# A change to a kernel

A Trainium2 kernel in raw Bass. Each change is traced through the code before it is run; then its result is given, and at the end why.

## The inputs

The reference program's inputs, by name, type and shape:

~~~text
x: float32 [6250, 256]
src: int32 [106250]
dst: int32 [106250]
L0_gnn_Wq1: float32 [64, 256]
L0_gnn_bq1: float32 [64]
L0_gnn_Wk1: float32 [64, 256]
L0_gnn_bk1: float32 [64]
L0_gnn_Wv1: float32 [64, 256]
L0_gnn_bv1: float32 [64]
L0_gnn_Ws1: float32 [64, 256]
L0_gnn_bs1: float32 [64]
L0_gnn_Wq2: float32 [64, 64]
L0_gnn_bq2: float32 [64]
L0_gnn_Wk2: float32 [64, 64]
L0_gnn_bk2: float32 [64]
L0_gnn_Wv2: float32 [64, 64]
L0_gnn_bv2: float32 [64]
L0_gnn_Ws2: float32 [64, 64]
L0_gnn_bs2: float32 [64]
L0_gnn_Wo: float32 [256, 64]
L0_gnn_bo: float32 [256]
L0_ffn_Wr: float32 [256, 8]
L0_ffn_br: float32 [8]
L0_ffn_W1: float32 [8, 256, 256]
L0_ffn_b1: float32 [8, 256]
L0_ffn_g1: float32 [8, 256]
L0_ffn_be1: float32 [8, 256]
L0_ffn_m1: float32 [8, 256]
L0_ffn_v1: float32 [8, 256]
L0_ffn_W2: float32 [8, 256, 256]
L0_ffn_b2: float32 [8, 256]
L0_ffn_g2: float32 [8, 256]
L0_ffn_be2: float32 [8, 256]
L0_ffn_m2: float32 [8, 256]
L0_ffn_v2: float32 [8, 256]
L0_ffn_Wo: float32 [8, 256, 256]
L0_ffn_bo: float32 [8, 256]
~~~

## The kernel

This version passes the check below. Parts that the changes do not touch are left out, as marked.

~~~python
from contextlib import ExitStack
import numpy as np
import concourse.bass as bass
from concourse import mybir
F32 = mybir.dt.float32
F32R = mybir.dt.float32r
BF16 = mybir.dt.bfloat16
I32 = mybir.dt.int32
ALU = mybir.AluOpType
ACT = mybir.ActivationFunctionType
AX = mybir.AxisListType
ts = bass.ts
P = 128
N, E, D = 6250, 106250, 256
HEADS, CH = 4, 16
HC = HEADS * CH
EXPERTS, HID = 8, 256
EXPERT_LAYERS = ("W1", "W2", "Wo")
KC = D // P
LN_EPS, BN_EPS, DEN_EPS = 1e-5, 1e-3, 1e-16
NT = -(-N // P)
NP = NT * P
GROUP = 7
NG = NT // GROUP
assert NG * GROUP == NT and NG % 2 == 1
STREAMS = 2
STEP = 512
TPB = STEP // P
UNROLL = 4
BLOCKS = -(-E // (STREAMS * STEP * UNROLL)) * UNROLL
STEPS = BLOCKS // UNROLL
EARLY = 1
HALF = BLOCKS * STEP
EP = STREAMS * HALF
ROW = HC + 2 * HEADS
DEN, MAX = HC, HC + HEADS
SCOLS = 128
SROWS = -(-E // SCOLS)
NEG = -3.0e38
SKIP = float(1 << 22)
Q0, K0, S0 = 0, HC, 3 * HC
PROJ = 4 * HC
HTOK = GROUP * P // 2
GTOK = GROUP * P
assert STEPS - 2 == len(EXPERT_LAYERS) * EXPERTS
def each_group(eng, body):
    body(0)
    with eng.Fori(1, NG) as g:
# ... lines 49 to 52 left out
class Steps:
    def __init__(self, eng, done, at=0):
        self.eng, self.done, self.at = eng, done, at
    def __call__(self, instruction):
        self.at = self.at + 1
        instruction.then_inc(self.done, 1)
        self.eng.wait_ge(self.done, self.at)
def build(nc, d):
    kv_t = nc.dram_tensor("kv_table", [NP, 2 * HC], F32, kind="Internal").ap()
    q_t = nc.dram_tensor("q_table", [NP, HC], F32, kind="Internal").ap()
    qz_t = nc.dram_tensor("q_at_starts", [EP, HC], F32, kind="Internal").ap()
    sum_t = nc.dram_tensor("running_sums", [EP, ROW], F32, kind="Internal").ap()
    mask_t = nc.dram_tensor("masks", [STREAMS, BLOCKS, 2 * STEP], BF16, kind="Internal").ap()
    qz_blocks = qz_t.rearrange("(b j p s) c -> b p j (s c)", j=TPB, p=P, s=STREAMS)
    sum_blocks = sum_t.rearrange("(b j p s) c -> b p j (s c)", j=TPB, p=P, s=STREAMS)
    kv_nodes = kv_t.rearrange("(i p) c -> p i c", p=P)
    q_nodes = q_t.rearrange("(i p) c -> p i c", p=P)
    with ExitStack() as whole:
        def keep(name, shape, dt=F32):
            return whole.enter_context(nc.sbuf_tensor(name, shape, dt))
# ... lines 73 to 76 left out
        start_row = keep("start_row", [P, NT], I32)
        end_row = keep("end_row", [P, NT], I32)
        span_bias = keep("span_bias", [P, NT])
        present = keep("present", [P, NT])
        cut_ix = keep("cut_ix", [16, 1], I32)
        cut_q = keep("cut_q", [16, HC])
        eps = keep("eps", [P, 1])
        skip = keep("skip", [P, NT, HC])
        edges = whole.enter_context(ExitStack())
        ix = edges.enter_context(nc.sbuf_tensor("ix", [P, BLOCKS, TPB * STREAMS], I32, side="right"))
        ix_in = whole.enter_context(nc.semaphore("ix_in"))
        kv_in = [whole.enter_context(nc.semaphore(f"kv_in{u}")) for u in range(UNROLL)]
        kv = edges.enter_context(nc.sbuf_tensor("kv", [P, UNROLL, TPB, STREAMS * 2 * HC], F32, side="right"))
        proj = first.enter_context(nc.sbuf_tensor("proj", [P, NT, PROJ], F32))
        def scatter_q(pool, done, g):
            for i in range(GROUP * g, GROUP * (g + 1)):
                pool.indirect_dma_start(qz_t, bass.IndirectOffsetOnAxis(start_row[:, i:i + 1], 0),
                                        proj[:, i, Q0:Q0 + HC], None,
                                        bounds_check=EP - 1, oob_is_err=False).then_inc(done, 16)
        def gather_cut(pool, stored, got):
            pool.wait_ge(stored, 16 * 2 * NG)
            pool.indirect_dma_start(cut_q[:, :], None, q_t, bass.IndirectOffsetOnAxis(cut_ix[:, :], 0),
                                    bounds_check=NP - 1, oob_is_err=False).then_inc(got, 16)
        def store_cut(sp, done, got, cut_done):
            sp.wait_ge(got, 16)
            sp.wait_ge(done, 16 * NT)
            sp.dma_start(qz_t[1:2, :], cut_q[0:1, :]).then_inc(cut_done, 16)
            sp.wait_ge(cut_done, 16)
        def gather_block(pool, b):
            for j in range(TPB):
                for s in range(STREAMS):
                    n = STREAMS * j + s
                    pool.indirect_dma_start(kv[:, b % UNROLL, j, 2 * HC * s:2 * HC * (s + 1)], None, kv_t,
                                            bass.IndirectOffsetOnAxis(ix[:, b, n:n + 1], 0)).then_inc(kv_in[b % UNROLL], 16)
# ... lines 111 to 121 stand in the diff
            step(step.eng.tensor_tensor(var, mean, mean, ALU.mult))
            step(step.eng.scalar_tensor_tensor(var, var, D / 4.0, stat[:, :, 2], ALU.mult, ALU.add))
            step(step.eng.tensor_tensor(var, var, stat[:, :, 5], ALU.add))
            step(step.eng.tensor_scalar(var, var, 1.0 / D, None, ALU.mult))
            step(step.eng.tensor_tensor(mean, stat[:, :, 1], stat[:, :, 4], ALU.add))
            step(step.eng.tensor_scalar(mean, mean, 0.5, None, ALU.mult))
        with ExitStack() as phase:
            def sb(name, shape, dt=F32):
                return phase.enter_context(nc.sbuf_tensor(name, shape, dt))
            def pb(name):
# ... lines 132 to 139 stand in the diff
            stat = sb("stat", [P, NT, 6])
            node_i = sb("node_i", [P, NT], I32)
            node = sb("node", [P, NT])
            samples_i = sb("samples_i", [P, SROWS], I32)
            samples = sb("samples", [P, SROWS])
            signs = sb("signs", [P, GROUP, SROWS], BF16)
            below = sb("below", [P, GROUP, SCOLS], BF16)
            half_less = sb("half_less", [P, NT])
            balance = sb("balance", [P, NT])
            found = sb("found", [P, NT])
            chunk_no = sb("chunk_no", [P, NT])
            chunk_ix = sb("chunk_ix", [P, NT], I32)
            chunk = sb("chunk", [P, NT, SCOLS], I32)
            start = sb("start", [P, NT + 1])
# ... lines 154 to 159 stand in the diff
            dst_b = sb("dst_b", [BLOCKS, STREAMS, STEP], I32)
            prev_b = sb("prev_b", [BLOCKS, STREAMS, STEP], I32)
            mask_b = sb("mask_b", [BLOCKS, STREAMS, 2, STEP], BF16)
            w1t = sb("w1t", [P, KC, PROJ])
            b1 = sb("b1", [P, PROJ])
            mean_less = sb("mean_less", [P, NT])
            xh = sb("xh", [P, 2, D])
            xT = sb("xT", [P, 2, KC, P])
            psT = [pb(f"psT{i}") for i in range(2)]
            psP = [pb(f"psP{i}") for i in range(4)]
            psN = pb("psN")
# ... lines 171 to 180 stand in the diff
            xhat_ready, turned, xT_ready, product, projected = (sem(n) for n in (
                "xhat_ready", "turned", "xT_ready", "product", "projected"))
            stored, scattered, cut_got, cut_done = (sem(n) for n in ("stored", "scattered", "cut_got", "cut_done"))
            samples_ready, counted, chunks, normed, row_step = (sem(n) for n in (
                "samples_ready", "counted", "chunks", "normed", "row_step"))
            block = phase.enter_context(nc.Block(no_gpsimd_drain=True))
            @block.sync
            def _(sp):
# ... lines 189 to 191 left out
                sp.dma_start(x_sb[:, :, :], d["x"].rearrange("(i p) c -> p i c", p=P)).then_inc(x_in, 16)
# ... lines 193 to 197 left out
                for m in range(FILLS):
                    if m >= len(filled):
                        sp.wait_ge(filled[m % len(filled)], 16 * (m // len(filled)))
                    if m == 2:
                        sp.wait_ge(masks_made, 1)
# ... lines 203 to 209 stand in the diff
            def _(pool):
                pool.iota(node_i[:, :], pattern=[[P, NT]], base=0, channel_multiplier=1).then_inc(numbered, 1)
                pool.memset(zeros[:, :], 0.0).then_inc(zeroed, 1)
                for m, v in ((identity, 0.0), (shift, 0.0), (wrap, 0.0), (head_sum, CH ** -0.5), (pick, 0.0)):
                    pool.memset(m[:, :], v).then_inc(made, 1)
                pool.wait_ge(made, 5)
                pool.affine_select(out=identity[:, :], in_=identity[:, :], compare_op=ALU.not_equal, fill=1.0,
                                   base=0, pattern=[[-1, P]], channel_multiplier=1).then_inc(constants, 1)
                pool.affine_select(out=shift[:, :], in_=shift[:, :], compare_op=ALU.not_equal, fill=1.0,
                                   base=-1, pattern=[[-1, P]], channel_multiplier=1).then_inc(constants, 1)
                pool.memset(wrap[0:1, P - 1:P], 1.0).then_inc(constants, 1)
                pool.affine_select(out=pick[:, :], in_=pick[:, :], compare_op=ALU.not_equal, fill=1.0,
                                   base=0, pattern=[[-CH, STREAMS * HEADS]], channel_multiplier=1).then_inc(constants, 1)
                blocks = head_sum[:, :].rearrange("p (j c) -> p j c", c=CH)
                pool.affine_select(out=blocks, in_=blocks, compare_op=ALU.is_ge, fill=0.0, base=0,
                                   pattern=[[-CH, P // CH], [0, CH]], channel_multiplier=1).then_inc(made, 1)
# ... lines 226 to 238 stand in the diff
                                                bounds_check=SROWS - 1, oob_is_err=False).then_inc(chunk_in[g], 16)
                for g in range(NG):
# ... lines 241 to 249 stand in the diff
                gather_cut(pool, stored, cut_got)
                pool.wait_ge(ix_in, 16)
                gather_early(pool)
            @block.scalar
            def _(act):
                act.wait_ge(samples_ready, 1)
                def group(g):
                    for u in range(GROUP):
                        t = GROUP * g + u
                        wait_past(act, counted, t - GROUP + 1)
                        act.activation(signs[:, u, :], samples[:, :], ACT.Sign, bias=half_less[:, ts(t, 1)], scale=-1.0,
                                       accum_out=balance[:, ts(t, 1)]).then_inc(counted, 1)
                each_group(act, group)
# ... lines 263 to 266 left out
                def group(g):
                    for k in range(GROUP + 1):
                        if k < GROUP:
                            t = GROUP * g + k
                            wait_past(act, turned, t if k == 0 else t - 1)
                            act.activation(xh[:, k % 2, :], x_sb[:, t, :], ACT.Identity, bias=mean_less[:, ts(t, 1)],
                                           scale=rstd[:, ts(t, 1)]).then_inc(xhat_ready, 1)
                        if k >= 1:
                            u, t = k - 1, GROUP * g + k - 1
                            act.wait_ge(turned, t + 1)
                            wait_past(act, product, t if u == 0 else t - 1)
                            act.activation(xT[:, u % 2, :, :].rearrange("p k n -> p (k n)"), psT[u % 2][:, 0:D],
                                           ACT.Copy).then_inc(xT_ready, 1)
                each_group(act, group)
            @block.tensor
# ... lines 282 to 289 stand in the diff
                            pe.wait_ge(xT_ready, t if k == 0 else t - 1)
                            for c in range(KC):
                                ins = pe.transpose(psT[k % 2][:, P * c:P * (c + 1)], xh[:, k % 2, P * c:P * (c + 1)], identity[:, :])
                            ins.then_inc(turned, 1)
                        if k >= 1:
                            u, t = k - 1, GROUP * g + k - 1
                            pe.wait_ge(xT_ready, t + 1)
                            before = 4 if u >= 4 else GROUP - 4 if u < 3 else GROUP
                            wait_past(pe, projected, t - before + 1)
                            for c in range(KC):
# ... lines 300 to 312 stand in the diff
                dve.memset(eps[:, :], LN_EPS).then_inc(eps_set, 1)
                step = Steps(dve, dve_step)
                dve.wait_ge(numbered, 1)
                step(dve.tensor_copy(node[:, :], node_i[:, :]))
                dve.wait_ge(samples_in, 16)
                step(dve.tensor_copy(samples[:, :], samples_i[:, :]))
                step(dve.tensor_scalar(half_less[:, :], node[:, :], -0.5, None, ALU.add))
                dve.sem_inc(samples_ready, 1)
                dve.wait_ge(edges_in, 32)
                step(dve.tensor_tensor(mask_b[:, :, 0, :], dst_b[:, :, :], prev_b[:, :, :], ALU.is_equal))
# ... lines 323 to 337 stand in the diff
                dve.sem_inc(normed, 1)
                dve.wait_ge(w_in, 32)
                def add_bias(g):
                    for k in range(GROUP):
                        t = GROUP * g + k
                        dve.wait_ge(product, t + 1)
                        dve.tensor_tensor(proj[:, t, :], psP[k % 4][:, 0:PROJ], b1[:, :], ALU.add).then_inc(projected, 1)
                def search(g):
                    of = ts(g, GROUP)
                    step_row = Steps(dve, row_step, 2 * g)
                    dve.wait_ge(chunks, g + 1)
# ... lines 349 to 360 stand in the diff
                dve.wait_ge(shifted, 1)
                step(dve.tensor_copy(nxt[:, :], psN[:, 0:NT]))
                first = start[:, 0:NT]
                step(dve.tensor_tensor(present[:, :], nxt[:, :], first, ALU.is_gt))
                step(dve.tensor_scalar(t0[:, :], first, float(HALF), 1.0 - 2 * HALF, ALU.is_ge, ALU.mult))
                step(dve.scalar_tensor_tensor(t0[:, :], first, 2.0, t0[:, :], ALU.mult, ALU.add))
# ... lines 367 to 379 stand in the diff
        q_in = [edge_sem(f"q_in{u}") for u in range(UNROLL)]
        mask_in = [edge_sem(f"mask_in{u}") for u in range(UNROLL)]
        rows_out = [edge_sem(f"rows_out{i}") for i in range(2)]
        cleared, kq_turned, v_turned, out_turned = (edge_sem(n) for n in ("cleared", "kq_turned", "v_turned", "out_turned"))
        q_held, kq_ready, logits_ready, carried, top_ready = (edge_sem(n) for n in (
            "q_held", "kq_ready", "logits_ready", "carried", "top_ready"))
# ... lines 386 to 388 left out
        def edge_phase(layer):
            with ExitStack() as phase:
                def sb(name, shape, dt=F32):
                    return phase.enter_context(nc.sbuf_tensor(f"{name}_{layer}", shape, dt))
                def pb(name):
                    return phase.enter_context(nc.psum_tensor(f"{name}_{layer}", [P, STEP], F32))
# ... lines 395 to 400 left out
                before = sb("before", [P, STEP])
# ... lines 402 to 417 left out
                def each_step(eng, body):
                    for i in range(past, past + peeled):
                        body(i)
                    with eng.Fori(past + peeled, past + STEPS) as i:
# ... lines 422 to 464 left out
                def _(pe):
                    def turn_kq(b, u, i):
# ... lines 467 to 470 left out
                        for j in range(TPB):
                            pe.transpose(kT[u % 2][:, P * j:P * (j + 1)], kv[:, u, j, 0::2], identity[:, :])
                            ins = pe.transpose(qT[:, P * j:P * (j + 1)], qz[:, u, j, :], identity[:, :])
                        ins.then_inc(kq_turned, 1)
# ... lines 475 to 479 left out
                    def turn_v(b, u, i):
                        wait_past(pe, weighted, b)
                        for j in range(TPB):
                            ins = pe.transpose(vT[:, P * j:P * (j + 1)], kv[:, u, j, 1::2], identity[:, :])
                        ins.then_inc(v_turned, 1)
                    def turn_results(b, u, i):
# ... lines 486 to 488 left out
                        for j in range(TPB):
                            of = slice(P * j, P * (j + 1))
                            pe.transpose(outT[:, of], run_v[:, u, of], identity[:, :])
                            pe.matmul(restT[:, 0, j, :], run_d[:, u, of], pick[:, :], start=True, stop=True)
                            ins = pe.matmul(restT[:, 1, j, :], top[:, u, of], pick[:, :],
                                            start=True, stop=True)
                        ins.then_inc(out_turned, 1)
                    each_block(pe, [turn_kq, logits, turn_v, turn_results])
                @block.vector
                def _(dve):
# ... lines 499 to 503 left out
                    if layer == 1:
                        dve.sem_inc(w_parted, 1)
# ... lines 506 to 509 left out
                    def hold_q(b, u, i):
# ... lines 511 to 514 left out
                        dve.tensor_tensor_scan(held_q[:, h, :], mask[:, u, 0, :], qT[:, :],
                                               held_q[:, 1 - h, STEP - 1:STEP], ALU.mult, ALU.add).then_inc(q_held, 1)
                        dve.wait_ge(q_held, b + 1)
                        wait_past(dve, logits_ready, b - 1)
                        dve.tensor_tensor(kq[:, h, :], kT[h][:, :], held_q[:, h, :], ALU.mult).then_inc(kq_ready, 1)
                    def maximum(b, u, i):
# ... lines 521 to 523 left out
                        dve.tensor_tensor(before[:, 0:1], top[:, (u - 1) % U, STEP - 1:STEP], mask[:, u, 1, 0:1],
                                          ALU.add).then_inc(carried, 1)
                        dve.wait_ge(carried, b + 1)
                        dve.wait_ge(logits_ready, b + 1)
                        dve.tensor_tensor_scan(before[:, 1:STEP], logit[:, 0:STEP - 1], mask[:, u, 1, 1:STEP],
                                               before[:, 0:1], ALU.max, ALU.add).then_inc(grown, 1)
# ... lines 530 to 534 left out
                    def sums(b, u, i):
# ... lines 536 to 538 left out
                        dve.tensor_tensor(wv[:, h, :], vT[:, :], ex[:, h, :], ALU.mult).then_inc(weighted, 1)
                        wait_past(dve, out_turned, b - U + 1)
                        wait_past(dve, d_summed, b)
                        dve.tensor_tensor_scan(run_d[:, u, :], keep_ex[:, :], ex[:, h, :],
                                               run_d[:, (u - 1) % U, STEP - 1:STEP], ALU.mult, ALU.add).then_inc(d_summed, 1)
                        dve.wait_ge(weighted, b + 1)
                        wait_past(dve, v_summed, b)
                        dve.tensor_tensor_scan(run_v[:, u, :], keep_ex[:, :], wv[:, h, :],
                                               run_v[:, (u - 1) % U, STEP - 1:STEP], ALU.mult, ALU.add).then_inc(v_summed, 1)
# ... lines 548 to 584 left out
        class NodeResults:
# ... lines 586 to 596 left out
            def distances(self, dve, step, of, fin):
                step(dve.tensor_tensor(self.mb[:, :, :], span_bias[:, of].unsqueeze(2).to_broadcast(all4),
                                       self.cut[:, MAX:MAX + HEADS].unsqueeze(1).to_broadcast(all4), ALU.add))
# ... lines 600 to 602 left out
            def sum_parts(self, dve, step, of, fin):
                step(dve.tensor_tensor(self.den[:, :, :], fin[:, :, DEN:DEN + HEADS], self.wx[:, :, 0, :], ALU.mult))
                step(dve.tensor_tensor(self.part[:, :, :], self.cut[:, DEN:DEN + HEADS].unsqueeze(1).to_broadcast(all4),
                                       self.wx[:, :, 1, :], ALU.mult))
                step(dve.scalar_tensor_tensor(self.den[:, :, :].rearrange("p i h -> p (i h)"), self.den[:, :, :].rearrange("p i h -> p (i h)"),
                                              DEN_EPS, self.part[:, :, :].rearrange("p i h -> p (i h)"), ALU.add, ALU.add))
                step(dve.reciprocal(self.den[:, :, :], self.den[:, :, :]))
                step(dve.tensor_tensor(self.den[:, :, :], self.den[:, :, :], present[:, of].unsqueeze(2).to_broadcast(all4), ALU.mult))
                step(dve.tensor_tensor(self.wx[:, :, :, :], self.wx[:, :, :, :], self.den[:, :, :].unsqueeze(2).to_broadcast([P, GROUP, 2, HEADS]), ALU.mult))
                step(dve.tensor_tensor(by_head(self.h[:, :, :]), by_head(fin[:, :, 0:HC]),
                                       self.wx[:, :, 0, :].unsqueeze(3).to_broadcast(all64), ALU.mult))
                step(dve.tensor_tensor(by_head(self.ov[:, :, :]), self.wx[:, :, 1, :].unsqueeze(3).to_broadcast(all64),
                                       self.cut[:, 0:HC].rearrange("p (h c) -> p h c", c=CH).unsqueeze(1).to_broadcast(all64), ALU.mult))
            def finish(self, dve, step, skip_path):
                step(dve.tensor_tensor(self.h[:, :, :], self.h[:, :, :], self.ov[:, :, :], ALU.add))
                step(dve.tensor_tensor(self.ov[:, :, :], self.h[:, :, :], skip_path, ALU.add))
# ... lines 619 to 622 left out
        def node_phase():
            with ExitStack() as phase:
                def sb(name, shape, dt=F32):
                    return phase.enter_context(nc.sbuf_tensor(f"{name}_n", shape, dt))
                def pb(name):
                    return phase.enter_context(nc.psum_tensor(f"{name}_n", [P, 512], F32))
                def sem(name):
                    return whole.enter_context(nc.semaphore(f"{name}_n"))
                G = GROUP
                AHEAD = 3
                fin = sb("fin", [P, NT, ROW])
# ... lines 634 to 638 left out
                fin_in = [sem(f"fin_in{g}") for g in range(NG)]
                w_in, cut_in, fins, weights_wanted, weights_ready, comb = (sem(n) for n in (
                    "w_in", "cut_in", "fins", "weights_wanted", "weights_ready", "comb"))
                ones, combined, turned, hT_ready, product, projected, skipped = (sem(n) for n in (
                    "ones", "combined", "turned", "hT_ready", "product", "projected", "skipped"))
                stored, scattered, cut_got, cut_done = (sem(n) for n in ("stored", "scattered", "cut_got", "cut_done"))
                block = phase.enter_context(nc.Block(no_gpsimd_drain=True))
                QUADS = (slice(0, 4), slice(4, G))
                def pair(n):
                    return slice(2 * n, min(2 * n + 2, G))
# ... lines 649 to 651 left out
                def _(sp):
                    sp.dma_start(res.cut[:, :], sum_t[2 * (HALF - 1)].partition_broadcast(P)).then_inc(cut_in, 16)
                    sp.dma_start(w_sb[:, :], d["proj2"]).then_inc(w_in, 16)
                    store_tables(sp, projected, 4, stored)
                    store_cut(sp, scattered, cut_got, cut_done)
                @block.gpsimd
                def _(pool):
# ... lines 659 to 663 left out
                    def announce(g):
                        pool.wait_ge(fin_in[g], 16 * G)
                        pool.sem_inc(fins, 1)
# ... lines 667 to 670 left out
                    for g in range(NG):
                        if g + AHEAD < NG:
                            gather(g + AHEAD)
                        if g + AHEAD - 1 < NG:
                            announce(g + AHEAD - 1)
                        pool.wait_ge(projected, 4 * (g + 1))
                        scatter_q(pool, scattered, g)
                    gather_cut(pool, stored, cut_got)
                    gather_early(pool)
                @block.tensor
                def _(pe):
                    pe.wait_ge(w_in, 16)
                    pe.wait_ge(ones, 1)
                    def group(g):
                        pe.wait_ge(combined, g + 1)
                        for n, tiles in enumerate(QUADS):
                            for k, u in enumerate(range(tiles.start, tiles.stop)):
                                ins = pe.matmul(psT[n][0:HC, P * k:P * (k + 1)], res.h[:, u, :], identity[:, :],
                                                start=True, stop=True)
                            ins.then_inc(turned, 1)
                        pe.wait_ge(hT_ready, 2 * g + 2)
                        for n in range(4):
                            wait_past(pe, skipped, 4 * g + n - 3)
                            for k, u in enumerate(range(pair(n).start, pair(n).stop)):
                                ins = pe.matmul(psP[n][:, PROJ * k:PROJ * (k + 1)], hT[:, P * u:P * (u + 1)], w_sb[:, :],
                                                start=True, stop=True)
                            ins.then_inc(product, 1)
                    each_group(pe, group)
                @block.scalar
                def _(act):
# ... lines 701 to 708 left out
                    def take_skip(g):
                        for n in range(4):
                            act.wait_ge(projected, 4 * g + n + 1)
                            tiles = bass.ds(G * g + pair(n).start, pair(n).stop - pair(n).start)
                            act.activation(skip[:, tiles, :], by_tile(psP[n], n)[:, :, S0:PROJ], ACT.Copy).then_inc(skipped, 1)
# ... lines 714 to 721 left out
                def _(dve):
# ... lines 723 to 725 left out
                    def combine(g):
# ... lines 727 to 730 left out
                        dve.sem_inc(weights_wanted, 1)
# ... lines 732 to 734 left out
                        res.finish(dve, step, proj[:, of, S0:PROJ]).then_inc(combined, 1)
                    def take_projections(g):
                        for n in range(4):
                            dve.wait_ge(product, 4 * g + n + 1)
                            tiles = bass.ds(G * g + pair(n).start, pair(n).stop - pair(n).start)
                            dve.tensor_copy(proj[:, tiles, 0:S0], by_tile(psP[n], n)[:, :, 0:S0]).then_inc(projected, 1)
# ... lines 741 to 745 left out
        def expert_phase():
            with ExitStack() as phase:
                def sb(name, shape, dt=F32):
                    return phase.enter_context(nc.sbuf_tensor(f"{name}_x", shape, dt))
                def pb(name):
                    return phase.enter_context(nc.psum_tensor(f"{name}_x", [P, 512], F32))
                def sem(name):
                    return whole.enter_context(nc.semaphore(f"{name}_x"))
                G = GROUP
# ... lines 755 to 764 left out
                stat = sb("stat", [P, G, 6])
# ... lines 766 to 790 left out
                consts_in, bn_in, bn_eps_set, bn_rooted, bn_step, folded, wr_split = (sem(n) for n in (
                    "consts_in", "bn_in", "bn_eps_set", "bn_rooted", "bn_step", "folded", "wr_split"))
                fin_in, x_in, combined, weights_wanted, weights_ready, comb = (sem(n) for n in (
                    "fin_in", "x_in", "combined", "weights_wanted", "weights_ready", "comb"))
                residual, stats_done, aggregated, rooted, norm, y_ready, y_high = (sem(n) for n in (
                    "residual", "stats_done", "aggregated", "rooted", "norm", "y_ready", "y_high"))
                smax, gap_ready, exp_ready, gate_ready, bias_added = (sem(n) for n in (
                    "smax", "gap_ready", "exp_ready", "gate_ready", "bias_added"))
                ones, stacked, stack_in = sem("ones"), sem("stacked"), sem("stack_in")
                in_bank, bank_read = sem("in_bank"), [sem(f"bank_read{i}") for i in range(2)]
                formed, relued, parted, out_formed, added, stored = (sem(n) for n in (
# ... lines 802 to 804 left out
                TURN_H, PROJECT, TURN_Y = 0, 2, 6
                ROUTE, TURN_GATE, BIAS = 10, 11, 13
# ... lines 807 to 837 left out
                def _(sp):
                    sp.sem_inc(stored, 16)
# ... lines 840 to 852 left out
                    with sp.Fori(0, NG) as g:
                        sp.wait_ge(added, FREE_ADDED + OUTS * (g + 1))
                        sp.dma_start(d["out"].rearrange("(i p) c -> p i c", p=P)[:, ts(g, G), :],
                                     total[:, :, :]).then_inc(stored, 16)
                    sp.wait_ge(stored, 16 * (NG + 1))
                @block.gpsimd
                def _(pool):
# ... lines 860 to 870 left out
                    pool.wait_ge(x_in, 16 * NG)
                @block.tensor
                def _(pe):
                    pe.sem_inc(out_formed, FREE_OUT)
                    pe.wait_ge(consts_in, 16 * CONSTS)
                    def before(p):
                        def turn_h():
                            pe.wait_ge(combined, p + 1)
                            for n, tiles in enumerate(QUADS):
                                wait_free(pe, p, TURN_H + n)
                                for k, u in enumerate(range(tiles.start, tiles.stop)):
                                    ins = pe.matmul(bank_of(TURN_H + n)[:, P * k:P * (k + 1)], h_parts[:, u, :].bitcast(F32), identity[:, :],
                                                    start=True, stop=True)
                                ins.then_inc(in_bank, 1)
                        def project(uses):
                            def go():
                                wait_read(pe, p, TURN_H)
                                wait_read(pe, p, TURN_H + 1)
                                for n in uses:
                                    wait_free(pe, p, PROJECT + n)
                                    for k, u in enumerate(range(pairs(n).start, pairs(n).stop)):
                                        out, of = bank_of(PROJECT + n)[:, D * k:D * (k + 1)], slice(P * u, P * (u + 1))
                                        pe.matmul(out, hT[:, of], wo_hi[:, :], start=True, stop=False)
                                        ins = pe.matmul(out, hT_one[:, of], wo_lo[:, :], start=False, stop=True)
                                    ins.then_inc(in_bank, 1)
                            return go
                        def turn_y(uses):
                            def go():
                                pe.wait_ge(y_ready, p + 1)
                                for n in uses:
                                    wait_free(pe, p, TURN_Y + n)
                                    for k, u in enumerate(range(pairs(n).start, pairs(n).stop)):
                                        for c in range(KC):
                                            at = 2 * P * c + P * k
                                            ins = pe.transpose(bank_of(TURN_Y + n)[:, at:at + P], y[:, u, P * c:P * (c + 1)], identity[:, :])
                                    ins.then_inc(in_bank, 1)
# ... lines 907 to 914 left out
                    def experts(g, pieces):
                        def hidden(e, layer):
                            n0 = place[e, layer]
                            for m in range(LH):
                                for half in range(2):
# ... lines 920 to 923 left out
                                    for c in range(KC):
                                        hi, lo = (y_hi, y_lo) if layer == 0 else (hid_hi[0], hid_lo[0])
                                        w_at = slice(HID * c + P * m, HID * c + P * (m + 1))
                                        ins = product(psH[n % len(psH)][:, 0:HTOK], c == 0, c == KC - 1,
                                                      (w_hi[:, EXPERTS * layer + e, w_at], w_lo[:, EXPERTS * layer + e, w_at]),
                                                      (hi[:, c, of], lo[:, c, of]))
                                    ins.then_inc(formed, 1)
                        def outputs(e):
                            pe.wait_ge(parted, FREE_PARTED + PER * g + place[e, 1] + 4)
                            for u in range(G):
                                n, of = G * e + u, slice(P * u, P * (u + 1))
                                pe.wait_ge(added, FREE_ADDED + OUTS * g + max(0, n + 1 - len(psO)))
                                for c in range(KC):
                                    w_at = slice(HID * c, HID * (c + 1))
                                    ins = product(psO[n % len(psO)][:, 0:D], c == 0, c == KC - 1,
                                                  (hid_hi[1][:, c, of], hid_lo[1][:, c, of]),
                                                  (w_hi[:, EXPERTS * 2 + e, w_at], w_lo[:, EXPERTS * 2 + e, w_at]))
                                ins.then_inc(out_formed, 1)
                        def route():
                            wait_free(pe, g, ROUTE)
                            for u in range(G):
# ... lines 945 to 950 left out
                                ins = pe.matmul(both, y_hi[:, 1, of], wr_parts[:, 1, :, :], start=False, stop=True)
                            ins.then_inc(in_bank, 1)
                        def turn_gate():
                            pe.wait_ge(gate_ready, g + 1)
                            for n, tiles in enumerate(QUADS):
                                wait_free(pe, g, TURN_GATE + n)
                                for k, u in enumerate(range(tiles.start, tiles.stop)):
                                    ins = pe.transpose(bank_of(TURN_GATE + n)[0:3 * EXPERTS, P * k:P * (k + 1)],
                                                       gate_parts[:, u, :, :].rearrange("p k e -> p (k e)").bitcast(F32), identity[:, :])
                                ins.then_inc(in_bank, 1)
                        def biases(uses):
                            wait_read(pe, g, TURN_GATE)
                            wait_read(pe, g, TURN_GATE + 1)
                            for n in uses:
                                wait_free(pe, g, BIAS + n)
                                for k, u in enumerate(range(pairs(n).start, pairs(n).stop)):
                                    ins = pe.matmul(bank_of(BIAS + n)[:, D * k:D * (k + 1)], gT[:, P * u:P * (u + 1)], bo24[:, :],
                                                    start=True, stop=True)
                                ins.then_inc(in_bank, 1)
# ... lines 970 to 991 left out
                def _(act):
                    act.sem_inc(relued, FREE_RELUED)
# ... lines 994 to 1065 left out
                def _(dve):
                    dve.sem_inc(parted, FREE_PARTED)
                    dve.sem_inc(added, FREE_ADDED)
# ... lines 1069 to 1077 left out
                    dve.sem_inc(folded, 1)
# ... lines 1079 to 1090 left out
                    dve.sem_inc(stacked, 1)
                    every = [P, G, EXPERTS]
                    COMB, NORM, SMAX = res.DISTANCES + res.SUMS + res.FINISH + 2, 8, 8
                    def before(p):
                        of = ts(p, G)
                        def sum_parts():
                            dve.wait_ge(fin_in, 16 * G * (p + 1))
                            res.distances(dve, Steps(dve, comb, COMB * p), of, fin)
                            dve.sem_inc(weights_wanted, 1)
# ... lines 1100 to 1107 left out
                        def add_x(uses):
                            def go():
# ... lines 1110 to 1114 left out
                                dve.tensor_tensor(x[:, tiles, :], x[:, tiles, :], y[:, tiles, :], ALU.add).then_inc(residual, 1)
                            return go
                        def statistics():
                            dve.wait_ge(residual, 2 * p + 2)
                            for u in range(G):
                                ins = dve.bn_stats(stat[:, u, :], x[:, u, :])
                            ins.then_inc(stats_done, 1)
                        def moments():
                            dve.wait_ge(stats_done, p + 1)
                            layer_norm_moments(Steps(dve, norm, NORM * p), mv[:, :, 0], mv[:, :, 1], stat)
                            dve.sem_inc(aggregated, 1)
                        def normalise():
                            dve.wait_ge(rooted, p + 1)
                            Steps(dve, norm, NORM * p + 7)(dve.reciprocal(rstd[:, :], rstd[:, :]))
                            for u in range(G):
                                ins = dve.tensor_scalar(y[:, u, :], x[:, u, :], mv[:, u, 0:1], rstd[:, u:u + 1], ALU.subtract, ALU.mult)
                            ins.then_inc(y_ready, 1)
# ... lines 1132 to 1144 left out
                    def experts(g, pieces):
# ... lines 1146 to 1154 left out
                        def score():
# ... lines 1156 to 1161 left out
                            dve.sem_inc(bank_read[ROUTE % 2], 1)
                            step(dve.tensor_reduce(red[:, :], gate[:, :, :], AX.X, ALU.max))
                            step(dve.tensor_tensor(gate[:, :, :], gate[:, :, :], red[:, :].unsqueeze(2).to_broadcast(every), ALU.subtract))
                            dve.sem_inc(gap_ready, 1)
# ... lines 1166 to 1173 left out
                        def add_biases(e, uses):
                            dve.wait_ge(added, FREE_ADDED + OUTS * g + G * e)
                            for n in uses:
                                tiles = pairs(n)
                                wait_in_bank(dve, g, BIAS + n)
                                dve.tensor_tensor(total[:, tiles, :], total[:, tiles, :],
                                                  bank_of(BIAS + n)[:, 0:(tiles.stop - tiles.start) * D].rearrange("p (u c) -> p u c", c=D),
                                                  ALU.add).then_inc(bias_added, 1)
                            dve.wait_ge(bias_added, 4 * g + uses[-1] + 1)
                            for n in uses:
                                dve.sem_inc(bank_read[(BIAS + n) % 2], 1)
                        def add_output(e, u):
# ... lines 1186 to 1190 left out
                            dve.scalar_tensor_tensor(total[:, u, :], psO[n % len(psO)][:, 0:D], gate[:, u, e:e + 1], so_far[:, u, :],
                                                     ALU.mult, ALU.add).then_inc(added, 1)
                        def add_outputs(e):
                            if e == 0:
                                dve.wait_ge(stored, 16 * g + 16)
# ... lines 1196 to 1269 left out
~~~

## The check

Each version is built for the chip and then run in the instruction-level simulator with its race detector on. The run must end, and the outputs must be finite and agree with the reference within bounds. A version can fail by a data race, a semaphore race, a deadlock, NaN or inf, wrong values, a read of memory that it has not written, or a refusal by the build. The simulator fills memory that was never written with NaN and refuses most reads of bytes that still belong to an earlier tile.

## Change 1, to the kernel above

~~~diff
--- before.py
+++ after.py
@@ -111,11 +111,13 @@
         def gather_early(pool):
             for b in range(EARLY):
                 gather_block(pool, b)
+        def store_group(sp, projected, per_group, stored, g):
+            sp.wait_ge(projected, per_group * g + per_group)
+            sp.dma_start(kv_nodes[:, ts(g, GROUP), :], proj[:, ts(g, GROUP), K0:S0]).then_inc(stored, 16)
+            sp.dma_start(q_nodes[:, ts(g, GROUP), :], proj[:, ts(g, GROUP), Q0:K0]).then_inc(stored, 16)
         def store_tables(sp, projected, per_group, stored):
             with sp.Fori(0, NG) as g:
-                sp.wait_ge(projected, per_group * g + per_group)
-                sp.dma_start(kv_nodes[:, ts(g, GROUP), :], proj[:, ts(g, GROUP), K0:S0]).then_inc(stored, 16)
-                sp.dma_start(q_nodes[:, ts(g, GROUP), :], proj[:, ts(g, GROUP), Q0:K0]).then_inc(stored, 16)
+                store_group(sp, projected, per_group, stored, g)
             sp.wait_ge(stored, 16 * 2 * NG)
         def layer_norm_moments(step, mean, var, stat):
             step(step.eng.tensor_tensor(mean, stat[:, :, 1], stat[:, :, 4], ALU.subtract))
@@ -132,8 +134,9 @@
                 return phase.enter_context(nc.psum_tensor(name, [P, 512], F32))
             def sem(name):
                 return whole.enter_context(nc.semaphore(name))
-            FILLS = 16
-            fill = qz_t.rearrange("(p r) c -> p (r c)", p=P).rearrange("p (m k n) -> m p k n", m=FILLS, k=32 // FILLS)
+            FILLS, IN_FLIGHT = 16, 4
+            fill = qz_t.rearrange("(m p k r) c -> m p k (r c)", m=FILLS, p=P, k=32 // FILLS)
+            ROUND = HALF * IN_FLIGHT // FILLS
             x_sb = sb("x_sb", [P, NT, D])
             mv = sb("mv", [P, NT, 2])
             rstd = sb("rstd", [P, NT])
@@ -154,6 +157,10 @@
             nxt = sb("nxt", [P, NT])
             t0 = sb("t0", [P, NT])
             t1 = sb("t1", [P, NT])
+            in_second = sb("in_second", [P, NG])
+            furthest = sb("furthest", [P, NG])
+            rounds = sb("rounds", [P, NG])
+            fill_wanted = sb("fill_wanted", [P, NG], I32)
             shift = sb("shift", [P, P])
             wrap = sb("wrap", [P, P])
             zeros = sb("zeros", [P, EP * HC // P // 32])
@@ -171,10 +178,11 @@
             x_in, w_in, edges_in, samples_in, cut_in = (sem(n) for n in (
                 "x_in", "w_in", "edges_in", "samples_in", "cut_in"))
             zeroed, constants, numbered, made = (sem(n) for n in ("zeroed", "constants", "numbered", "made"))
-            filled = [sem(f"filled{n}") for n in range(4)]
+            filled = [sem(f"filled{n}") for n in range(IN_FLIGHT)]
+            fill_wanted_set, fill_passed, fill_there = (sem(n) for n in ("fill_wanted_set", "fill_passed", "fill_there"))
             chunk_in = [sem(f"chunk_in{g}") for g in range(NG)]
-            pool_step, started, shifted = (sem(n) for n in (
-                "pool_step", "started", "shifted"))
+            chunk_set, started, shifted = (sem(n) for n in (
+                "chunk_set", "started", "shifted"))
             dve_step, stats_done, aggregated, rooted, eps_set = (sem(n) for n in (
                 "dve_step", "stats_done", "aggregated", "rooted", "eps_set"))
             rows_ready, masks_made, masks_out = sem("rows_ready"), sem("masks_made"), sem("masks_out")
@@ -203,7 +211,16 @@
                         for s in range(STREAMS):
                             sp.dma_start(mask_t[s], mask_b[:, s, :, :].rearrange("b m c -> b (m c)")).then_inc(masks_out, 16)
                     sp.dma_start(fill[m], zeros[:, :].unsqueeze(1).to_broadcast([P, 32 // FILLS, EP * HC // P // 32])).then_inc(filled[m % len(filled)], 16)
-                store_tables(sp, projected, GROUP, stored)
+                sp.wait_ge(fill_wanted_set, 1)
+                for g in range(NG):
+                    filled_by = sp.value_load(fill_wanted[0:1, g:g + 1], min_val=16, max_val=16 * FILLS // IN_FLIGHT)
+                    for fill_part in filled:
+                        sp.wait_ge(fill_part, filled_by)
+                        sp.sem_inc(fill_passed, 1)
+                    sp.wait_ge(fill_passed, IN_FLIGHT * (g + 1))
+                    sp.sem_inc(fill_there, 1)
+                    store_group(sp, projected, GROUP, stored, g)
+                sp.wait_ge(stored, 16 * 2 * NG)
                 sp.wait_ge(masks_out, 16 * STREAMS)
                 store_cut(sp, scattered, cut_got, cut_done)
             @block.gpsimd
@@ -226,13 +243,8 @@
                 pool.wait_ge(made, 6)
                 pool.affine_select(out=blocks, in_=blocks, compare_op=ALU.is_ge, fill=0.0, base=CH - 1,
                                    pattern=[[CH, P // CH], [0, CH]], channel_multiplier=-1).then_inc(constants, 1)
-                step = Steps(pool, pool_step)
                 for g in range(NG):
-                    of = slice(GROUP * g, GROUP * (g + 1))
-                    pool.wait_ge(counted, GROUP * (g + 1))
-                    step(pool.tensor_scalar(chunk_no[:, of], balance[:, of], 0.5, SROWS / 2.0 - 1, ALU.mult, ALU.add))
-                    step(pool.tensor_scalar(chunk_no[:, of], chunk_no[:, of], 0.0, None, ALU.max))
-                    step(pool.tensor_copy(chunk_ix[:, of], chunk_no[:, of]))
+                    pool.wait_ge(chunk_set, g + 1)
                     for i in range(GROUP * g, GROUP * (g + 1)):
                         pool.indirect_dma_start(chunk[:, i, :], None, d["edge_rows"],
                                                 bass.IndirectOffsetOnAxis(chunk_ix[:, i:i + 1], 0),
@@ -241,9 +253,8 @@
                     pool.wait_ge(chunk_in[g], 16 * GROUP)
                     pool.sem_inc(chunks, 1)
                 pool.wait_ge(rows_ready, 1)
-                for fill_part in filled:
-                    pool.wait_ge(fill_part, 16 * FILLS // len(filled))
                 for g in range(NG):
+                    pool.wait_ge(fill_there, g + 1)
                     pool.wait_ge(projected, GROUP * (g + 1))
                     scatter_q(pool, scattered, g)
                 pool.wait_ge(cut_in, 16)
@@ -282,8 +293,10 @@
             def _(pe):
                 pe.wait_ge(constants, 5)
                 pe.wait_ge(w_in, 32)
-                def group(g):
+                def group(g, between=None):
                     for k in range(GROUP + 1):
+                        if between and k == 5:
+                            between()
                         if k < GROUP:
                             t = GROUP * g + k
                             pe.wait_ge(xhat_ready, t + 1)
@@ -300,13 +313,14 @@
                                 ins = pe.matmul(psP[u % 4][:, 0:PROJ], xT[:, u % 2, c, :], w1t[:, c, :],
                                                 start=(c == 0), stop=(c == KC - 1))
                             ins.then_inc(product, 1)
+                def shift_starts():
+                    pe.wait_ge(started, 1)
+                    pe.matmul(psN[:, 0:NT], shift[:, :], start[:, 0:NT], start=True, stop=False)
+                    pe.matmul(psN[:, 0:NT], wrap[:, :], start[:, 1:NT + 1], start=False, stop=True).then_inc(shifted, 1)
                 group(0)
-                with pe.Fori(1, NG // 2 + 1) as g:
-                    group(g)
-                pe.wait_ge(started, 1)
-                pe.matmul(psN[:, 0:NT], shift[:, :], start[:, 0:NT], start=True, stop=False)
-                pe.matmul(psN[:, 0:NT], wrap[:, :], start[:, 1:NT + 1], start=False, stop=True).then_inc(shifted, 1)
-                with pe.Fori(NG // 2 + 1, NG) as g:
+                group(1)
+                group(2, shift_starts)
+                with pe.Fori(3, NG) as g:
                     group(g)
             @block.vector
             def _(dve):
@@ -323,15 +337,30 @@
                 step(dve.memset(mask_b[0:1, 1, 0, 0:1], 0.0))
                 step(dve.tensor_scalar(mask_b[:, :, 1, :], mask_b[:, :, 0, :], -NEG, NEG, ALU.mult, ALU.add))
                 dve.sem_inc(masks_made, 1)
+                def choose_chunks(g):
+                    of = slice(GROUP * g, GROUP * (g + 1))
+                    dve.wait_ge(counted, GROUP * (g + 1))
+                    step(dve.tensor_scalar(chunk_no[:, of], balance[:, of], 0.5, SROWS / 2.0 - 1, ALU.mult, ALU.add))
+                    step(dve.tensor_scalar(chunk_no[:, of], chunk_no[:, of], 0.0, None, ALU.max))
+                    step(dve.tensor_copy(chunk_ix[:, of], chunk_no[:, of]))
+                    dve.sem_inc(chunk_set, 1)
+                def statistics(g):
+                    for i in range(GROUP * g, GROUP * (g + 1)):
+                        ins = dve.bn_stats(stat[:, i, :], x_sb[:, i, :])
+                    ins.then_inc(stats_done, 1)
+                for g in range(3):
+                    choose_chunks(g)
                 dve.wait_ge(x_in, 16)
-                with dve.Fori(0, NG) as g:
-                    for u in range(GROUP):
-                        ins = dve.bn_stats(stat[:, ts(GROUP * g + u, 1), :].rearrange("p i c -> p (i c)"), x_sb[:, GROUP * g + u, :])
-                    ins.then_inc(stats_done, 1)
+                for g in range(3):
+                    statistics(2 * g)
+                    statistics(2 * g + 1)
+                    choose_chunks(3 + g)
+                statistics(NG - 1)
                 dve.wait_ge(stats_done, NG)
                 step_norm = Steps(dve, stats_done, NG)
                 layer_norm_moments(step_norm, mv[:, :, 0], mv[:, :, 1], stat)
                 dve.sem_inc(aggregated, 1)
+                choose_chunks(NG - 1)
                 dve.wait_ge(rooted, 1)
                 step_norm(dve.reciprocal(rstd[:, :], rstd[:, :]))
                 step_norm(dve.scalar_tensor_tensor(mean_less[:, :], mv[:, :, 0], -1.0, rstd[:, :], ALU.mult, ALU.mult))
@@ -349,12 +378,13 @@
                     step_row(dve.tensor_tensor(below[:, :, :], chunk[:, of, :],
                                                node[:, of].unsqueeze(2).to_broadcast([P, GROUP, SCOLS]), ALU.is_lt))
                     step_row(dve.tensor_reduce(found[:, of], below[:, :, :], AX.X, ALU.add))
-                with dve.Fori(0, NG // 2) as g:
-                    add_bias(g)
-                    search(2 * g)
-                    search(2 * g + 1)
-                add_bias(NG // 2)
-                search(NG - 1)
+                with dve.Fori(0, 4) as g:
+                    search(g)
+                add_bias(0)
+                search(4)
+                add_bias(1)
+                search(5)
+                search(6)
                 step(dve.memset(start[:, NT:NT + 1], float(E)))
                 step(dve.scalar_tensor_tensor(start[:, 0:NT], chunk_no[:, :], float(SCOLS), found[:, :], ALU.mult, ALU.add))
                 dve.sem_inc(started, 1)
@@ -367,13 +397,22 @@
                 step(dve.tensor_scalar(t1[:, :], present[:, :], -SKIP, SKIP, ALU.mult, ALU.add))
                 step(dve.tensor_tensor(start_row[:, :], t0[:, :], t1[:, :], ALU.add))
                 dve.sem_inc(rows_ready, 1)
+                step(dve.tensor_scalar(in_second[:, :], start[:, 0:NT:GROUP], -1.0, 0.0, ALU.add, ALU.max))
+                step(dve.tensor_scalar(in_second[:, :], in_second[:, :], float(HALF), -float(HALF), ALU.is_ge, ALU.mult))
+                step(dve.tensor_scalar(furthest[:, :], start[:, GROUP:NT + 1:GROUP], -1.0, 0.0, ALU.add, ALU.max))
+                step(dve.tensor_tensor(furthest[:, :], furthest[:, :], in_second[:, :], ALU.add))
+                step(dve.tensor_scalar(rounds[:, :], furthest[:, :], float(ROUND), 1.0, ALU.is_ge, ALU.add))
+                for n in range(2, FILLS // IN_FLIGHT):
+                    step(dve.scalar_tensor_tensor(rounds[:, :], furthest[:, :], float(n * ROUND), rounds[:, :], ALU.is_ge, ALU.add))
+                step(dve.tensor_scalar(fill_wanted[:, :], rounds[:, :], 16.0, None, ALU.mult))
+                dve.sem_inc(fill_wanted_set, 1)
                 step(dve.tensor_scalar(t0[:, :], first, float(HALF), None, ALU.is_lt))
                 step(dve.scalar_tensor_tensor(t0[:, :], nxt[:, :], float(HALF), t0[:, :], ALU.is_gt, ALU.mult))
                 step(dve.tensor_scalar(span_bias[:, :], t0[:, :], -NEG, NEG, ALU.mult, ALU.add))
                 step(dve.tensor_scalar(nxt[:, :], nxt[:, :], -1.0, 0.0, ALU.add, ALU.max))
                 step(dve.tensor_scalar(t0[:, :], nxt[:, :], float(HALF), 1.0 - 2 * HALF, ALU.is_ge, ALU.mult))
                 step(dve.scalar_tensor_tensor(end_row[:, :], nxt[:, :], 2.0, t0[:, :], ALU.mult, ALU.add))
-                with dve.Fori(NG // 2 + 1, NG) as g:
+                with dve.Fori(2, NG) as g:
                     add_bias(g)
         def edge_sem(name):
             return whole.enter_context(nc.semaphore(name))
~~~

### Trace

1. The hunks, in order.
 - `store_group` is split out of `store_tables`; the wait and the two stores keep their text.
 - `fill` gets a new layout of `qz_t`; `IN_FLIGHT=4` and `ROUND` are new.
 - Four small tiles are added: `in_second`, `furthest`, `rounds`, `fill_wanted` (I32).
 - Semaphores: `fill_wanted_set`, `fill_passed`, `fill_there` are added, and `chunk_set` replaces `pool_step`.
 - SP: loads `fill_wanted`, waits on the `filled` parts, signals `fill_there`, and stores each group unrolled.
 - Pool: chunk arithmetic removed (waits `chunk_set`); the full `filled` wait is replaced by `fill_there`.
 - PE: groups 0, 1, 2 unrolled, shift matmuls at k==5 of group 2, loop 3..6.
 - DVE: `choose_chunks`, `statistics`, reordered searches and `add_bias`, the rounds arithmetic, tail loop 2..6.

2. Constants. NT=49, NG=7. 106250/4096 rounds up to 26, so BLOCKS=104, STEPS=26, HALF=53248, EP=106496. The `zeros` width is 106496*64/128/32=1664.

3. Fill shape. `(m p k r)` with 16*128*2*r=106496 gives r=26 and r*c=1664. `fill[m]` is [128, 2, 1664], equal to the broadcast source. Fill m covers rows 6656m to 6656m+6655, and sixteen of them cover 106496, so no row stays unwritten.

4. Does a round match ROUND? Fills 0..3 cover rows 0..26623. Row is 2e in stream 0 and 2(e-HALF)+1 in stream 1, so round 1 covers local edges 0..13311. ROUND = 53248*4/16 = 13312. Four rounds reach 53248.

5. Is `fill_wanted` large enough for each scatter? On partition 0, `start[:, 0:NT:GROUP]` takes columns 0,7,..,42 and `start[:, GROUP:NT+1:GROUP]` takes 7,..,49, seven each. Column 49 is set to E by the memset before. Partition 0 of column 7g is node 896g, the first of the group; the next column is the group's end. A present node has start at most end-1.
 - Wholly in stream 0: `furthest`=end-1, and rounds = 1 + comparisons with 13312, 26624, 39936. Local edge 13312 gives 2, which is right.
 - Straddling HALF: first-1 < HALF, so nothing is subtracted; if end-1>=HALF all comparisons hold and rounds=4.
 - Start exactly HALF: first-1 is below HALF, also 4 rounds, conservative.
 - Start above HALF: HALF is subtracted and end-1-HALF bounds every local edge.
 The last group ends at E: 106249-53248=53001, above 39936, giving 64. Values are 16..64, inside `min_val=16`, `max_val=64`.

6. Filled semaphores. Fill m>=4 waits `16 * (m // len(filled))` on its own semaphore, so each has one DMA in flight and 16r means fill round r landed, agreeing with the Trainium skill's DMA page that only the full multiple of 16 shows landing. SP issued m=12..15 after seeing 48 on each. Only the last round can be pending at the first group, and a group touching it waits for 64.

7. Pool lost its direct wait. `fill_there` reaches g+1 only after SP passes four `filled` waits and `sp.wait_ge(fill_passed, IN_FLIGHT * (g + 1))`, and SP is the only incrementer of both. Pool waits `fill_there, g + 1` and `projected` before `scatter_q`. Could an early scatter collide with a pending round-4 fill? Live rows are disjoint by step 5; skipped rows get SKIP and fall outside `bounds_check=EP - 1`. A detector that books an indirect destination as the whole tensor would object. The seven scatters of a group already overlap one another in `qz_t` with no wait, which speaks for row accuracy though not across queues. This is a residual risk, not a line-proven fault.

8. After the loop, group 6 forces all fills to 64, so `store_cut` and later reads of `qz_t` follow every fill.

9. Chunk numbers on DVE. `counted` at 7(g+1) covers the balances. Balance is 2*less-831; times 0.5 plus 414.5 is less-1, an integer, so the int cast does not round. Each op goes through `step`, then `chunk_set` rises. Groups 0,1,2, then 3,4,5, then 6: seven in order, and Pool reads `chunk_ix` after `g + 1`. The ACT sign groups need only `samples_ready` and their own count, so no cycle with `aggregated` or `rooted` arises.

10. `statistics`: calls 0..5 then 6 make stats_done=7=NG before `Steps(dve, stats_done, NG)`. `x_in` is waited first. The output slice `stat[:, i, :]` is [P,6], as `bn_stats` is given elsewhere in the kernel.

11. Search. The loop 0..3 starts at row_step 2g, then 4, 5, 6 start at 8, 10, 12, two increments each. `chunks` needs only Pool. Pool needs all seven `chunk_set`, issued before the first search.

12. PE against DVE. Group 1: t=7,8,9 need projected 5,6,7 from `add_bias(0)`; t=10 needs 4; t=11 needs 8, which `add_bias(1)` gives after product 8. Group 2 before k==5: u=0,1,2 need 12,13,14, and u=3 (before=7) needs 11. All are met by 14. Is u=4, t=18, needing 15, reached first? No: `between()` runs at the top of k=5, ahead of that matmul. DVE reaches `started` after `add_bias(1)` and search 6 with no need of group 2. PE then signals `shifted`, DVE goes on and finally `add_bias(2)`. The cycle does not exist.

13. `add_bias` counts: 0, 1, then Fori 2..6 gives 49 in order. Bank k%4 matches `psP[u % 4]`. `psN` is its own bank and its two matmuls stay adjacent, start then stop, so no other `first_mm` falls in that zero region.

14. SP waiting `fill_wanted_set` before any store: DVE sets it without needing `stored`. SP has issued masks and fills already, with `masks_made` raised before the chunk work. The last waits, `stored` 224 and then `cut_got`, are met by seven pairs of stores and by Pool after its scatters.

15. Data overlap on DVE: `start` is only read after `started`; `rounds` and the rest are written in stepped order before reading. `t0`, `nxt` and `first` are untouched by the inserted lines. `fill_wanted` is an SBUF int32 tile; SP reads it after the final step.

16. Space in bytes per partition: x_sb and proj 100352, chunk 25088, kv 16384, skip 12544, three edge tiles 12288, signs 11634, zeros 6656, samples pair 6648, ix 3328, w1t 2048, xh and xT 4096, below 1792, b1 1024, stat 1176, mv 392, sixteen [P,NT] tiles 3136, start 200, shift and wrap 1024, cut tiles and eps 264: 210074. Identity, head_sum and pick, whose declarations are left out, are about 1056 by their use. New tiles add 112 (128 if rounded to 32). That is about 211258 against about 212,800, tight but inside. Three semaphores are added, though the full count is not visible.

17. Weighing. No printed line yields a cycle, a missing wait or a wrong count. The riskiest new access is a Pool scatter into `qz_t` while last-round fills are pending; `sp.wait_ge(fill_part, filled_by)` ahead of `fill_there` closes it, with the bound of step 5. The rest of the risk is the detector's treatment of indirect destinations and the register-valued wait. The forecast is that the version should pass.

Verdict before the run: it passes the check (chance of passing: 80 in 100).

### Result

The version passed the check. It also gave the right result on a Trainium2 chip.

## Why change 1 passed

A near version deadlocked:

~~~text
DeadlockException: Deadlock detected!
simulate(): machine quiescent with 19 timeline(s) still parked — deadlock:
  Core 0: PE waits for DVE, DVE waits for PE.
  The program has branches, so an instruction said to be still to come may never run.
  Core 0: PE is stuck at I-1035 (Matmult, kernel.py:312): projected (Sem143) is 14 and must be >= 15. DVE I-1425 (TensorTensor, kernel.py:371) would add 1, but comes 26 instructions after I-1373, where DVE is stuck; 6 more instructions would add to it.
  Core 0: DVE is stuck at I-1373 (TensorCopy, kernel.py:39
~~~

From that version to this one:

~~~diff
--- before.py
+++ after.py
@@ -136,5 +136,4 @@
                 return whole.enter_context(nc.semaphore(name))
             FILLS, IN_FLIGHT = 16, 4
-            BEFORE_STARTS = 3
             fill = qz_t.rearrange("(m p k r) c -> m p k (r c)", m=FILLS, p=P, k=32 // FILLS)
             ROUND = HALF * IN_FLIGHT // FILLS
@@ -295,6 +294,8 @@
                 pe.wait_ge(constants, 5)
                 pe.wait_ge(w_in, 32)
-                def group(g):
+                def group(g, between=None):
                     for k in range(GROUP + 1):
+                        if between and k == 5:
+                            between()
                         if k < GROUP:
                             t = GROUP * g + k
@@ -313,11 +314,12 @@
                                                 start=(c == 0), stop=(c == KC - 1))
                             ins.then_inc(product, 1)
+                def shift_starts():
+                    pe.wait_ge(started, 1)
+                    pe.matmul(psN[:, 0:NT], shift[:, :], start[:, 0:NT], start=True, stop=False)
+                    pe.matmul(psN[:, 0:NT], wrap[:, :], start[:, 1:NT + 1], start=False, stop=True).then_inc(shifted, 1)
                 group(0)
-                with pe.Fori(1, BEFORE_STARTS) as g:
-                    group(g)
-                pe.wait_ge(started, 1)
-                pe.matmul(psN[:, 0:NT], shift[:, :], start[:, 0:NT], start=True, stop=False)
-                pe.matmul(psN[:, 0:NT], wrap[:, :], start[:, 1:NT + 1], start=False, stop=True).then_inc(shifted, 1)
-                with pe.Fori(BEFORE_STARTS, NG) as g:
+                group(1)
+                group(2, shift_starts)
+                with pe.Fori(3, NG) as g:
                     group(g)
             @block.vector
~~~

The easiest place to break is the mutual wait of PE and DVE in group 2. DVE runs only `add_bias(0)` and `add_bias(1)`, 14 increments of `projected`, before `dve.wait_ge(shifted, 1)`; `add_bias(2)` comes after it. On PE, u=4 of group 2 is t=18 with `before` 4, so it needs `projected` at 15. The `shifted` increment must therefore come before that matmul.

`if between and k == 5:` does this: `between()` runs at the top of k=5, ahead of u=4. Matmuls u=0 to u=3 need 12, 13, 14 and 11, all met by 14. `started` needs nothing further from PE, so `shift_starts` runs and DVE goes on.

The near version placed `pe.wait_ge(started, 1)` and the two `psN` matmuls after a whole group. Its message matches: PE at a Matmult with `projected` "is 14 and must be >= 15", and the DVE TensorTensor that would add 1 lying 26 instructions beyond where DVE is stuck. The message is cut off, so DVE's TensorCopy is likely `step(dve.tensor_copy(nxt[:, :], psN[:, 0:NT]))`, behind the `shifted` wait. The deciding rule comes from the code's counts and from the message: each engine takes its own stream in order, so an increment placed behind a blocked wait cannot release it.

The trace in hindsight. The forecast was right. Step 12 decided it: it found t=18 needing 15 and placed `between()` ahead of that matmul, which is exactly the cycle the near version hit. Step 16's total, recounted, holds at 210074 plus 1056 plus 128, 211258, but rests partly on left-out declarations for identity, head_sum and pick. Step 7's doubt, whether the detector books an indirect scatter as the whole of `qz_t`, and step 17's doubt about the register-valued wait are settled for the check by this pass. The correct chip result agrees, though one run does not prove every timing. Step 17 named the scatter as riskiest; the near run shows the PE and DVE order was at least as fragile.

To carry over. When a handshake between two engines is moved into a stream of bank-reuse waits, compute for each matmul the count it needs and the count the other engine reaches before its own blocking wait, then place the handshake ahead of the first matmul that needs more.
